# Raw-semaphore two-layer GNN kernel: mean aggregation with fused linear layers, hard-max attention and two layer norms

A Trainium2 kernel in raw Bass, reviewed for correctness before it was run.

## The reference

~~~python
import numpy as np
import jax
import jax.numpy as jnp
def _softmax(x, axis=-1):
    return jax.nn.softmax(x, axis=axis)
def _gelu(x):
    return jax.nn.gelu(x, approximate=True)
def _silu(x):
    return jax.nn.silu(x)
def _sigmoid(x):
    return jax.nn.sigmoid(x)
def _layernorm(x, axis=-1, eps=1e-05):
    m = jnp.mean(x, axis=axis, keepdims=True)
    v = jnp.var(x, axis=axis, keepdims=True)
    return (x - m) / jnp.sqrt(v + eps)
def _scatter_add(tgt, idx, src, axis=0):
    return tgt.at[idx].add(src)
def _segment_sum(src, seg, n):
    return jax.ops.segment_sum(src, seg, n)
kernel_name = 'mk_adj_resnorm_d2_adj_r2_3b7705'
def setup_inputs(seed: int=0):
    np.random.seed(seed)
    _w = jnp.asarray
    def _rec_inputs():
        import jax
        import jax.numpy as jnp
        _gk = jax.random.key(seed)
        x = -0.0002928 + 1 * jax.random.normal(jax.random.fold_in(_gk, 1), (4096, 256), jnp.float32)
        _a = jax.random.bernoulli(jax.random.fold_in(_gk, 2), 0.000488281, (4096, 4096))
        _a = jnp.logical_or(_a, jnp.swapaxes(_a, -1, -2))
        _a = jnp.logical_or(_a, jnp.eye(4096, dtype=bool))
        adj = _a.astype(jnp.int32)
        return (x, adj)
    x, adj = _rec_inputs()
    def _L0_gnn_setup():
        import jax, jax.numpy as jnp
        import numpy as np
        N, D_IN, D_OUT = (4096, 256, 256)
        key = jax.random.key(seed)
        ks = jax.random.split(key, 8)
        scale_in = 1.0 / np.sqrt(D_IN)
        scale_cat = 1.0 / np.sqrt(2 * D_OUT)
        return {'x': jax.random.normal(ks[0], (N, D_IN), dtype=jnp.float32), 'adj': jax.random.randint(ks[1], (N, N), 0, 2, dtype=jnp.int32), 'W_self': jax.random.uniform(ks[2], (D_IN, D_OUT), jnp.float32, -scale_in, scale_in), 'b_self': jax.random.uniform(ks[3], (D_OUT,), jnp.float32, -scale_in, scale_in), 'W_nb': jax.random.uniform(ks[4], (D_IN, D_OUT), jnp.float32, -scale_in, scale_in), 'b_nb': jax.random.uniform(ks[5], (D_OUT,), jnp.float32, -scale_in, scale_in), 'W_comb': jax.random.uniform(ks[6], (2 * D_OUT, D_OUT), jnp.float32, -scale_cat, scale_cat), 'b_comb': jax.random.uniform(ks[7], (D_OUT,), jnp.float32, -scale_cat, scale_cat)}
    _L0_gnn_all = _L0_gnn_setup()
    _L0_gnn_in = {k: v for k, v in _L0_gnn_all.items() if k in ('W_self', 'b_self', 'W_nb', 'b_nb', 'W_comb', 'b_comb')}
    del _L0_gnn_all
    def _L1_gnn_setup():
        import jax, jax.numpy as jnp
        import numpy as np
        N = 2048
        IN_FEAT = 256
        EMBED = 256
        HEADS = 8
        HEAD_DIM = EMBED // HEADS
        SCALING = HEAD_DIM ** (-0.5)
        key = jax.random.key(seed)
        ks = jax.random.split(key, 7)
        x = jax.random.normal(ks[0], (N, IN_FEAT), dtype=jnp.float32)
        adj = jax.random.randint(ks[1], (N, N), 0, 2, dtype=jnp.int32)
        s = 0.04
        WQ = jax.random.normal(ks[2], (EMBED, IN_FEAT), dtype=jnp.float32) * s
        WK = jax.random.normal(ks[3], (EMBED, IN_FEAT), dtype=jnp.float32) * s
        WV = jax.random.normal(ks[4], (EMBED, IN_FEAT), dtype=jnp.float32) * s
        we = jax.random.normal(ks[5], (1, HEAD_DIM), dtype=jnp.float32) * 0.1
        be = jnp.zeros((1,), dtype=jnp.float32)
        return {'x': x, 'adj': adj, 'WQ': WQ, 'WK': WK, 'WV': WV, 'we': we, 'be': be}
    _L1_gnn_all = _L1_gnn_setup()
    _L1_gnn_in = {k: v for k, v in _L1_gnn_all.items() if k in ('WQ', 'WK', 'WV', 'we', 'be')}
    del _L1_gnn_all
    return {'x': x, 'adj': adj, 'L0_gnn_W_self': _L0_gnn_in['W_self'], 'L0_gnn_b_self': _L0_gnn_in['b_self'], 'L0_gnn_W_nb': _L0_gnn_in['W_nb'], 'L0_gnn_b_nb': _L0_gnn_in['b_nb'], 'L0_gnn_W_comb': _L0_gnn_in['W_comb'], 'L0_gnn_b_comb': _L0_gnn_in['b_comb'], 'L1_gnn_WQ': _L1_gnn_in['WQ'], 'L1_gnn_WK': _L1_gnn_in['WK'], 'L1_gnn_WV': _L1_gnn_in['WV'], 'L1_gnn_we': _L1_gnn_in['we'], 'L1_gnn_be': _L1_gnn_in['be']}
def reference(x, adj, L0_gnn_W_self, L0_gnn_b_self, L0_gnn_W_nb, L0_gnn_b_nb, L0_gnn_W_comb, L0_gnn_b_comb, L1_gnn_WQ, L1_gnn_WK, L1_gnn_WV, L1_gnn_we, L1_gnn_be):
    import jax
    import jax.numpy as jnp
    def _L0_gnn_ref(x, adj, W_self, b_self, W_nb, b_nb, W_comb, b_comb):
        import jax, jax.numpy as jnp
        import numpy as np
        N, D_IN, D_OUT = (4096, 256, 256)
        mask = (adj > 0).astype(x.dtype)
        deg = jnp.sum(mask, axis=1, keepdims=True)
        agg = mask @ x / jnp.maximum(deg, 1.0)
        self_f = x @ W_self + b_self
        nb_f = agg @ W_nb + b_nb
        combined = jnp.concatenate([self_f, nb_f], axis=-1)
        out = combined @ W_comb + b_comb
        return jax.nn.relu(out)
    def _L1_gnn_ref(x, adj, WQ, WK, WV, we, be):
        import jax, jax.numpy as jnp
        import numpy as np
        N = 2048
        IN_FEAT = 256
        EMBED = 256
        HEADS = 8
        HEAD_DIM = EMBED // HEADS
        SCALING = HEAD_DIM ** (-0.5)
        n = x.shape[0]
        Q = (x @ WQ.T).reshape(n, HEADS, HEAD_DIM).transpose(1, 0, 2)
        K = (x @ WK.T).reshape(n, HEADS, HEAD_DIM).transpose(1, 0, 2)
        V = (x @ WV.T).reshape(n, HEADS, HEAD_DIM).transpose(1, 0, 2)
        energy = Q @ we.T + be
        attn = jnp.einsum('hqd,hkd->hqk', Q, K) * SCALING + energy
        attn = attn + jnp.where(adj > 0, 0.0, -jnp.inf)
        attn = jax.nn.softmax(attn, axis=-1)
        hard = (attn == jnp.max(attn, axis=-1, keepdims=True)).astype(jnp.float32) / HEADS
        out = jnp.einsum('hqk,hkd->hqd', hard, V)
        return out.transpose(1, 0, 2).reshape(n, EMBED)
    x = _layernorm(x + _L0_gnn_ref(x, adj, L0_gnn_W_self, L0_gnn_b_self, L0_gnn_W_nb, L0_gnn_b_nb, L0_gnn_W_comb, L0_gnn_b_comb), axis=-1)
    x = _layernorm(x + _L1_gnn_ref(x, adj, L1_gnn_WQ, L1_gnn_WK, L1_gnn_WV, L1_gnn_we, L1_gnn_be), axis=-1)
    return x
_drawn_inputs = setup_inputs
def setup_inputs(seed=0):
    import zlib
    import numpy as np
    out = dict(_drawn_inputs(seed))
    spreads = {}
    factors = {'L0_gnn_b_self': 4.718, 'L0_gnn_b_nb': 4.036, 'L0_gnn_b_comb': 2.672}
    for name, (base, spread) in spreads.items():
        noise = np.random.default_rng([zlib.crc32(name.encode()), seed]).standard_normal(out[name].shape)
        drawn = base * np.exp(spread * noise) if base else spread * noise
        out[name] = jnp.asarray(drawn.astype(out[name].dtype))
    for name, factor in factors.items():
        out[name] = (out[name] * factor).astype(out[name].dtype)
    return out
~~~

## The kernel

A first version; none has passed the check yet.

The kernel runs both graph layers in one block with hand-written semaphores. It folds `W_self`, `W_nb` and `W_comb` into one fused weight and bias. It then loops over 128-row tiles for masked aggregation, for linear plus layer norm plus Q/K/V, for per-head attention, and for the closing layer norm. Intermediates go through Internal DRAM tensors. Binary masks are transposed in bf16 on the tensor engine, while all contractions stay in fp32.

~~~python
from contextlib import ExitStack
import concourse.bass as bass
from concourse import mybir
ALU = mybir.AluOpType
ACT = mybir.ActivationFunctionType
F32 = mybir.dt.float32
I32 = mybir.dt.int32
BF16 = mybir.dt.bfloat16
AX_X = mybir.AxisListType.X
P = 128
N = 4096
D = 256
HEADS = 8
HD = D // HEADS
TILES = N // P
KC = D // P
SCALING = HD ** -0.5
EPS = 1e-5
BIG = 1e30
def gnn_kernel(nc, x, adj, W_self, b_self, W_nb, b_nb, W_comb, b_comb, WQ, WK, WV, we, be, out):
    ctx = ExitStack()
    with ctx:
        def sb(name, shape, dt=F32):
            return ctx.enter_context(nc.sbuf_tensor(name, shape, dt))
        def sem(name):
            return ctx.enter_context(nc.semaphore(name))
        def dram(name, shape, dt=F32):
            return nc.dram_tensor(name, shape, dt, kind="Internal").ap()
        bank = [ctx.enter_context(nc.psum_tensor(f"bank{i}", [P, 512], F32)) for i in range(8)]
        agg_d = dram("agg_d", [N, D])
        x1_d = dram("x1_d", [N, D])
        qT_d = dram("qT_d", [D, N])
        kT_d = dram("kT_d", [D, N])
        v_d = dram("v_d", [N, D])
        att_d = dram("att_d", [N, D])
        ident = sb("ident", [P, P])
        identb = sb("identb", [P, P], BF16)
        ones = sb("ones", [1, P])
        w_raw = sb("w_raw", [P, 5, KC, D])
        w_comb = sb("w_comb", [P, 2 * KC, D])
        b_col = sb("b_col", [P, 2, KC])
        bc_row = sb("bc_row", [1, D])
        w_t = sb("w_t", [P, 5, KC, D])
        w_fused = sb("w_fused", [P, 2 * KC, D])
        b_fused = sb("b_fused", [1, D])
        we_col = sb("we_col", [HD, 1])
        be_col = sb("be_col", [P, 1])
        s_const = sem("s_const")
        s_wload = sem("s_wload")
        s_wtr = sem("s_wtr")
        s_wtc = sem("s_wtc")
        s_fuse = sem("s_fuse")
        s_fusec = sem("s_fusec")
        x_all = sb("x_all", [P, TILES, D])
        adjt = sb("adjt", [P, N], I32)
        mask = sb("mask", [P, N], BF16)
        maskT = sb("maskT", [P, TILES, P])
        deg = sb("deg", [P, 4])
        agg_sb = sb("agg_sb", [P, D])
        s_xall = sem("s_xall")
        s_adj = sem("s_adj")
        s_mask = sem("s_mask")
        s_deg = sem("s_deg")
        s_mT = sem("s_mT")
        s_mTc = sem("s_mTc")
        s_agg = sem("s_agg")
        s_aggs = sem("s_aggs")
        s_aggst = sem("s_aggst")
        xa = sb("xa", [P, 2, D])
        xaT = sb("xaT", [P, 2 * KC, P])
        y = sb("y", [P, D])
        st = sb("st", [P, 12])
        x1 = sb("x1", [P, D])
        x1T = sb("x1T", [P, KC, P])
        qkT = sb("qkT", [P, 4, P])
        v_sb = sb("v_sb", [P, D])
        s_xa = sem("s_xa")
        s_xaT = sem("s_xaT")
        s_xaTc = sem("s_xaTc")
        s_lin = sem("s_lin")
        s_ln = sem("s_ln")
        s_sq = sem("s_sq")
        s_x1 = sem("s_x1")
        s_x1T = sem("s_x1T")
        s_x1Tc = sem("s_x1Tc")
        s_qkv = sem("s_qkv")
        s_qkvc = sem("s_qkvc")
        s_tst = sem("s_tst")
        kT_h = sb("kT_h", [HD, N])
        v_h = sb("v_h", [P, TILES, HD])
        qT_h = sb("qT_h", [HD, P])
        sc = sb("sc", [P, N])
        madd = sb("madd", [P, N], BF16)
        hard = sb("hard", [P, N], BF16)
        hardT = maskT
        en = sb("en", [P, 1])
        sm = sb("sm", [P, 8])
        o_sb = sb("o_sb", [P, HD])
        s_kv = sem("s_kv")
        s_aq = sem("s_aq")
        s_m2 = sem("s_m2")
        s_en = sem("s_en")
        s_sc = sem("s_sc")
        s_scc = sem("s_scc")
        s_smx = sem("s_smx")
        s_exp = sem("s_exp")
        s_hard = sem("s_hard")
        s_hT = sem("s_hT")
        s_hTc = sem("s_hTc")
        s_o = sem("s_o")
        s_oc = sem("s_oc")
        s_ost = sem("s_ost")
        s_fl = sem("s_fl")
        s_fln = sem("s_fln")
        s_fsq = sem("s_fsq")
        s_fy = sem("s_fy")
        s_fst = sem("s_fst")
        s_held = {k: sem(f"s_held_{k}") for k in ("sp", "pe", "dve", "act")}
        def hold(eng, name):
            eng.sem_inc(s_held[name], 1)
        block = ctx.enter_context(nc.Block())
        def prep_sync(sp):
            for i, w in enumerate((W_self, W_nb, WQ, WK, WV)):
                sp.dma_start(w_raw[:, i, :, :], w.rearrange("(c p) n -> p c n", p=P)).then_inc(s_wload, 16)
            sp.dma_start(w_comb[:, :, :], W_comb.rearrange("(c p) n -> p c n", p=P)).then_inc(s_wload, 16)
            with nc.allow_non_contiguous_dma("bias columns, 1 KB each"):
                sp.dma_start(b_col[:, 0, :], b_self.rearrange("(c p) -> p c", p=P)).then_inc(s_wload, 16)
                sp.dma_start(b_col[:, 1, :], b_nb.rearrange("(c p) -> p c", p=P)).then_inc(s_wload, 16)
                sp.dma_start(we_col[:, :], we.rearrange("a d -> d a")).then_inc(s_wload, 16)
            sp.dma_start(bc_row[:, :], b_comb.rearrange("(a n) -> a n", a=1)).then_inc(s_wload, 16)
            sp.dma_start(be_col[:, :], be.rearrange("(a n) -> a n", a=1).partition_broadcast(P) if False else be.rearrange("(a n) -> a n", a=1).broadcast_to([P, 1])).then_inc(s_wload, 16)
        WLOADS = 11 * 16
        def prep_gpsimd(pool):
            pool.memset(ident[:, :], 0.0).then_inc(s_const, 1)
            pool.memset(identb[:, :], 0.0).then_inc(s_const, 1)
            pool.memset(ones[:, :], 1.0).then_inc(s_const, 1)
            pool.wait_ge(s_const, 3)
            for m in (ident, identb):
                pool.affine_select(out=m[:, :], in_=m[:, :], compare_op=ALU.not_equal, fill=1.0, base=0,
                                   pattern=[[-1, P]], channel_multiplier=1).then_inc(s_const, 1)
        def prep_tensor(pe):
            pe.wait_ge(s_const, 5)
            pe.wait_ge(s_wload, WLOADS)
            for i in range(5):
                for r in range(KC):
                    for c in range(KC):
                        last = pe.transpose(bank[i][:, c * D + r * P:c * D + (r + 1) * P],
                                            w_raw[:, i, r, c * P:(c + 1) * P], ident[:, :])
                last.then_inc(s_wtr, 1)
            pe.wait_ge(s_wtc, 2)
            for half in range(2):
                for m in range(KC):
                    for k in range(KC):
                        last = pe.matmul(bank[5 + half][:, m * D:(m + 1) * D],
                                         w_t[:, half, k, m * P:(m + 1) * P], w_comb[:, half * KC + k, :],
                                         start=(k == 0), stop=(k == KC - 1))
            for half in range(2):
                for k in range(KC):
                    pe.matmul(bank[7][0:1, 0:D], b_col[:, half, k:k + 1], w_comb[:, half * KC + k, :],
                              start=(half + k == 0), stop=False)
            last = pe.matmul(bank[7][0:1, 0:D], ones[0:1, 0:1], bc_row[:, :], start=False, stop=True)
            last.then_inc(s_fuse, 1)
        def prep_vector(dve):
            for i in range(5):
                dve.wait_ge(s_wtr, i + 1)
                dve.tensor_copy(w_t[:, i, :, :].rearrange("p c n -> p (c n)"), bank[i][:, :]).then_inc(s_wtc, 1)
            dve.wait_ge(s_fuse, 1)
            for half in range(2):
                dve.tensor_copy(w_fused[:, half * KC:(half + 1) * KC, :].rearrange("p c n -> p (c n)"),
                                bank[5 + half][:, :]).then_inc(s_fusec, 1)
            dve.tensor_copy(b_fused[:, :], bank[7][0:1, 0:D]).then_inc(s_fusec, 1)
            dve.wait_ge(s_wtc, 5)
            dve.wait_ge(s_fusec, 3)
        def agg_sync(sp):
            sp.dma_start(x_all[:, :, :], x.rearrange("(t p) d -> p t d", p=P)).then_inc(s_xall, 16)
            with sp.Fori(0, TILES) as t:
                sp.dma_start(adjt[:, :], adj[bass.ds(t * P, P), :]).then_inc(s_adj, 16)
                sp.wait_ge(s_aggs, t + 1)
                hold(sp, "sp")
                sp.dma_start(agg_d[bass.ds(t * P, P), :], agg_sb[:, :]).then_inc(s_aggst, 16)
                sp.wait_ge(s_aggst, t * 16 + 16)
                hold(sp, "sp")
        def agg_vector(dve):
            with dve.Fori(0, TILES) as t:
                dve.wait_ge(s_adj, t * 16 + 16)
                dve.tensor_scalar(mask[:, :], adjt[:, :], 0.0, None, ALU.is_gt).then_inc(s_mask, 1)
                dve.wait_ge(s_mask, t + 1)
                dve.tensor_reduce(deg[:, 0:1], mask[:, :], AX_X, ALU.add).then_inc(s_deg, 1)
                dve.wait_ge(s_deg, t * 3 + 1)
                dve.tensor_scalar(deg[:, 1:2], deg[:, 0:1], 1.0, None, ALU.max).then_inc(s_deg, 1)
                dve.wait_ge(s_deg, t * 3 + 2)
                dve.reciprocal(deg[:, 2:3], deg[:, 1:2]).then_inc(s_deg, 1)
                for b in range(4):
                    dve.wait_ge(s_mT, t * 4 + (b + 1))
                    dve.tensor_copy(maskT[:, 8 * b:8 * b + 8, :].rearrange("p c r -> p (c r)"),
                                    bank[b][:, :].bitcast(BF16)).then_inc(s_mTc, 1)
                dve.wait_ge(s_agg, t + 1)
                dve.wait_ge(s_deg, t * 3 + 3)
                dve.tensor_scalar(agg_sb[:, :], bank[4][:, 0:D], deg[:, 2:3], None, ALU.mult).then_inc(s_aggs, 1)
        def agg_tensor(pe):
            pe.wait_ge(s_xall, 16)
            with pe.Fori(0, TILES) as t:
                pe.wait_ge(s_mask, t + 1)
                for b in range(4):
                    for c in range(8):
                        last = pe.transpose(bank[b][:, :].bitcast(BF16)[:, c * P:(c + 1) * P],
                                            mask[:, (8 * b + c) * P:(8 * b + c + 1) * P], identb[:, :])
                    last.then_inc(s_mT, 1)
                for b in range(4):
                    pe.wait_ge(s_mTc, t * 4 + (b + 1))
                    for c in range(8 * b, 8 * b + 8):
                        last = pe.matmul(bank[4][:, 0:D], maskT[:, c, :], x_all[:, c, :],
                                         start=(c == 0), stop=(c == TILES - 1))
                last.then_inc(s_agg, 1)
        def tail_sync(sp):
            with sp.Fori(0, TILES) as t:
                sp.dma_start(xa[:, 0, :], x[bass.ds(t * P, P), :]).then_inc(s_xa, 16)
                sp.dma_start(xa[:, 1, :], agg_d[bass.ds(t * P, P), :]).then_inc(s_xa, 16)
                sp.wait_ge(s_x1, t + 1)
                hold(sp, "sp")
                sp.dma_start(x1_d[bass.ds(t * P, P), :], x1[:, :]).then_inc(s_tst, 16)
                sp.wait_ge(s_qkvc, t * 2 + 2)
                hold(sp, "sp")
                sp.dma_start(qT_d.rearrange("(c p) n -> p c n", p=P)[:, :, bass.ds(t * P, P)], qkT[:, 0:2, :]).then_inc(s_tst, 16)
                sp.dma_start(kT_d.rearrange("(c p) n -> p c n", p=P)[:, :, bass.ds(t * P, P)], qkT[:, 2:4, :]).then_inc(s_tst, 16)
                sp.dma_start(v_d[bass.ds(t * P, P), :], v_sb[:, :]).then_inc(s_tst, 16)
                sp.wait_ge(s_tst, t * 64 + 64)
                hold(sp, "sp")
        def tail_tensor(pe):
            with pe.Fori(0, TILES) as t:
                pe.wait_ge(s_xa, t * 32 + 32)
                for i in range(2 * KC):
                    last = pe.transpose(bank[0][:, i * P:(i + 1) * P], xa[:, i // KC, (i % KC) * P:(i % KC + 1) * P], ident[:, :])
                last.then_inc(s_xaT, 1)
                pe.wait_ge(s_xaTc, t + 1)
                for i in range(2 * KC):
                    pe.matmul(bank[1][:, 0:D], xaT[:, i, :], w_fused[:, i, :], start=(i == 0), stop=False)
                pe.matmul(bank[1][:, 0:D], ones[:, :], b_fused[:, :], start=False, stop=True).then_inc(s_lin, 1)
                pe.wait_ge(s_x1, t + 1)
                for i in range(KC):
                    last = pe.transpose(bank[2][:, i * P:(i + 1) * P], x1[:, i * P:(i + 1) * P], ident[:, :])
                last.then_inc(s_x1T, 1)
                pe.wait_ge(s_x1Tc, t + 1)
                for j in range(4):
                    for k in range(KC):
                        pe.matmul(bank[3][:, j * P:(j + 1) * P], w_t[:, 2 + j // 2, k, (j % 2) * P:(j % 2 + 1) * P],
                                  x1T[:, k, :], start=(k == 0), stop=(k == KC - 1))
                for k in range(KC):
                    last = pe.matmul(bank[4][:, 0:D], x1T[:, k, :], w_t[:, 4, k, :], start=(k == 0), stop=(k == KC - 1))
                last.then_inc(s_qkv, 1)
        def tail_vector(dve):
            with dve.Fori(0, TILES) as t:
                dve.wait_ge(s_xaT, t + 1)
                dve.tensor_copy(xaT[:, :, :].rearrange("p c r -> p (c r)"), bank[0][:, :]).then_inc(s_xaTc, 1)
                dve.wait_ge(s_lin, t + 1)
                dve.scalar_tensor_tensor(y[:, :], bank[1][:, 0:D], 0.0, xa[:, 0, :], ALU.max, ALU.add).then_inc(s_ln, 1)
                dve.wait_ge(s_ln, t * 4 + 1)
                dve.bn_stats(st[:, 0:6], y[:, :]).then_inc(s_ln, 1)
                dve.wait_ge(s_ln, t * 4 + 2)
                hold(dve, "dve")
                dve.bn_aggr(st[:, 6:8], st[:, 0:6]).then_inc(s_ln, 1)
                dve.wait_ge(s_ln, t * 4 + 3)
                dve.tensor_scalar(st[:, 8:9], st[:, 7:8], EPS, None, ALU.add).then_inc(s_ln, 1)
                dve.wait_ge(s_sq, t * 2 + 1)
                dve.reciprocal(st[:, 10:11], st[:, 9:10]).then_inc(s_sq, 1)
                dve.wait_ge(s_sq, t * 2 + 2)
                dve.tensor_scalar(x1[:, :], y[:, :], st[:, 6:7], st[:, 10:11], ALU.subtract, ALU.mult).then_inc(s_x1, 1)
                dve.wait_ge(s_x1T, t + 1)
                dve.tensor_copy(x1T[:, :, :].rearrange("p c r -> p (c r)"), bank[2][:, 0:D]).then_inc(s_x1Tc, 1)
                dve.wait_ge(s_qkv, t + 1)
                dve.tensor_copy(qkT[:, :, :].rearrange("p c r -> p (c r)"), bank[3][:, :]).then_inc(s_qkvc, 1)
                dve.tensor_copy(v_sb[:, :], bank[4][:, 0:D]).then_inc(s_qkvc, 1)
        def tail_scalar(act):
            with act.Fori(0, TILES) as t:
                act.wait_ge(s_ln, t * 4 + 4)
                act.activation(st[:, 9:10], st[:, 8:9], ACT.Sqrt).then_inc(s_sq, 1)
        def att_sync(sp):
            with sp.Fori(0, HEADS) as h:
                sp.dma_start(kT_h[:, :], kT_d[bass.ds(h * HD, HD), :]).then_inc(s_kv, 16)
                with nc.allow_non_contiguous_dma("a head's 128-byte rows of V"):
                    sp.dma_start(v_h[:, :, :], v_d.rearrange("(t p) d -> p t d", p=P)[:, :, bass.ds(h * HD, HD)]).then_inc(s_kv, 16)
                with sp.Fori(0, TILES) as t:
                    n = h * TILES + t
                    sp.dma_start(adjt[:, :], adj[bass.ds(t * P, P), :]).then_inc(s_aq, 16)
                    sp.dma_start(qT_h[:, :], qT_d[bass.ds(h * HD, HD), bass.ds(t * P, P)]).then_inc(s_aq, 16)
                    sp.wait_ge(s_oc, n + 1)
                    hold(sp, "sp")
                    with nc.allow_non_contiguous_dma("a head's 128-byte rows"):
                        sp.dma_start(att_d[bass.ds(t * P, P), bass.ds(h * HD, HD)], o_sb[:, :]).then_inc(s_ost, 16)
                    sp.wait_ge(s_ost, n * 16 + 16)
                    hold(sp, "sp")
        def att_tensor(pe):
            with pe.Fori(0, HEADS) as h:
                pe.wait_ge(s_kv, h * 32 + 32)
                hold(pe, "pe")
                with pe.Fori(0, TILES) as t:
                    n = h * TILES + t
                    pe.wait_ge(s_aq, n * 32 + 32)
                    pe.matmul(bank[4][:, 0:1], qT_h[:, :], we_col[:, :], start=True, stop=True).then_inc(s_en, 1)
                    for c in range(8):
                        if c >= 4:
                            pe.wait_ge(s_scc, n * 8 + (c - 3))
                        pe.matmul(bank[c % 4][:, :], qT_h[:, :], kT_h[:, c * 512:(c + 1) * 512],
                                  start=True, stop=True).then_inc(s_sc, 1)
                    pe.wait_ge(s_hard, n + 1)
                    for b in range(4):
                        if b >= 2:
                            pe.wait_ge(s_hTc, n * 4 + (b - 1))
                        for c in range(8):
                            last = pe.transpose(bank[5 + b % 2][:, :].bitcast(BF16)[:, c * P:(c + 1) * P],
                                                hard[:, (8 * b + c) * P:(8 * b + c + 1) * P], identb[:, :])
                        last.then_inc(s_hT, 1)
                    pe.wait_ge(s_hTc, n * 4 + 4)
                    for c in range(TILES):
                        last = pe.matmul(bank[7][:, 0:HD], hardT[:, c, :], v_h[:, c, :],
                                         start=(c == 0), stop=(c == TILES - 1))
                    last.then_inc(s_o, 1)
        def att_vector(dve):
            with dve.Fori(0, HEADS) as h:
                with dve.Fori(0, TILES) as t:
                    n = h * TILES + t
                    dve.wait_ge(s_aq, n * 32 + 32)
                    dve.tensor_scalar(mask[:, :], adjt[:, :], 0.0, None, ALU.is_gt).then_inc(s_m2, 1)
                    dve.wait_ge(s_m2, n * 3 + 1)
                    dve.tensor_scalar(madd[:, :], mask[:, :], 1.0, BIG, ALU.subtract, ALU.mult).then_inc(s_m2, 1)
                    dve.wait_ge(s_en, n + 1)
                    dve.tensor_scalar(en[:, :], bank[4][:, 0:1], be_col[:, :], None, ALU.add).then_inc(s_m2, 1)
                    dve.wait_ge(s_m2, n * 3 + 3)
                    for c in range(8):
                        dve.wait_ge(s_sc, n * 8 + (c + 1))
                        dve.tensor_scalar(sc[:, c * 512:(c + 1) * 512], bank[c % 4][:, :], SCALING, en[:, :],
                                          ALU.mult, ALU.add).then_inc(s_scc, 1)
                    dve.wait_ge(s_scc, n * 8 + 8)
                    dve.tensor_tensor(sc[:, :], sc[:, :], madd[:, :], ALU.add).then_inc(s_smx, 1)
                    dve.wait_ge(s_smx, n * 6 + 1)
                    dve.tensor_reduce(sm[:, 0:1], sc[:, :], AX_X, ALU.max, negate=True).then_inc(s_smx, 1)
                    dve.wait_ge(s_exp, n + 1)
                    dve.reciprocal(sm[:, 2:3], sm[:, 1:2]).then_inc(s_smx, 1)
                    dve.wait_ge(s_smx, n * 6 + 3)
                    dve.tensor_scalar(sc[:, :], sc[:, :], sm[:, 2:3], None, ALU.mult).then_inc(s_smx, 1)
                    dve.wait_ge(s_smx, n * 6 + 4)
                    dve.tensor_reduce(sm[:, 3:4], sc[:, :], AX_X, ALU.max).then_inc(s_smx, 1)
                    dve.wait_ge(s_smx, n * 6 + 5)
                    dve.scalar_tensor_tensor(hard[:, :], sc[:, :], sm[:, 3:4], mask[:, :], ALU.is_equal, ALU.mult).then_inc(s_hard, 1)
                    dve.tensor_scalar(sm[:, 4:5], sm[:, 3:4], 1.0, None, ALU.mult).then_inc(s_smx, 1)
                    for b in range(4):
                        dve.wait_ge(s_hT, n * 4 + (b + 1))
                        dve.tensor_copy(hardT[:, 8 * b:8 * b + 8, :].rearrange("p c r -> p (c r)"),
                                        bank[5 + b % 2][:, :].bitcast(BF16)).then_inc(s_hTc, 1)
                    dve.wait_ge(s_o, n + 1)
                    dve.tensor_scalar(o_sb[:, :], bank[7][:, 0:HD], 1.0 / HEADS, None, ALU.mult).then_inc(s_oc, 1)
        def att_scalar(act):
            with act.Fori(0, HEADS) as h:
                with act.Fori(0, TILES) as t:
                    n = h * TILES + t
                    act.wait_ge(s_smx, n * 6 + 2)
                    act.activation(sc[:, :], sc[:, :], ACT.Exp, bias=sm[:, 0:1], accum_out=sm[:, 1:2]).then_inc(s_exp, 1)
        def fin_sync(sp):
            with sp.Fori(0, TILES) as t:
                sp.dma_start(xa[:, 0, :], x1_d[bass.ds(t * P, P), :]).then_inc(s_fl, 16)
                sp.dma_start(xa[:, 1, :], att_d[bass.ds(t * P, P), :]).then_inc(s_fl, 16)
                sp.wait_ge(s_fy, t + 1)
                hold(sp, "sp")
                sp.dma_start(out[bass.ds(t * P, P), :], x1[:, :]).then_inc(s_fst, 16)
                sp.wait_ge(s_fst, t * 16 + 16)
                hold(sp, "sp")
        def fin_vector(dve):
            with dve.Fori(0, TILES) as t:
                dve.wait_ge(s_fl, t * 32 + 32)
                dve.tensor_tensor(y[:, :], xa[:, 0, :], xa[:, 1, :], ALU.add).then_inc(s_fln, 1)
                dve.wait_ge(s_fln, t * 4 + 1)
                dve.bn_stats(st[:, 0:6], y[:, :]).then_inc(s_fln, 1)
                dve.wait_ge(s_fln, t * 4 + 2)
                hold(dve, "dve")
                dve.bn_aggr(st[:, 6:8], st[:, 0:6]).then_inc(s_fln, 1)
                dve.wait_ge(s_fln, t * 4 + 3)
                dve.tensor_scalar(st[:, 8:9], st[:, 7:8], EPS, None, ALU.add).then_inc(s_fln, 1)
                dve.wait_ge(s_fsq, t * 2 + 1)
                dve.reciprocal(st[:, 10:11], st[:, 9:10]).then_inc(s_fsq, 1)
                dve.wait_ge(s_fsq, t * 2 + 2)
                dve.tensor_scalar(x1[:, :], y[:, :], st[:, 6:7], st[:, 10:11], ALU.subtract, ALU.mult).then_inc(s_fy, 1)
        def fin_scalar(act):
            with act.Fori(0, TILES) as t:
                act.wait_ge(s_fln, t * 4 + 4)
                act.activation(st[:, 9:10], st[:, 8:9], ACT.Sqrt).then_inc(s_fsq, 1)
        @block.sync
        def _(sp):
            prep_sync(sp)
            agg_sync(sp)
            tail_sync(sp)
            att_sync(sp)
            fin_sync(sp)
        @block.gpsimd
        def _(pool):
            prep_gpsimd(pool)
        @block.tensor
        def _(pe):
            prep_tensor(pe)
            agg_tensor(pe)
            pe.wait_ge(s_fusec, 3)
            pe.wait_ge(s_wtc, 5)
            tail_tensor(pe)
            att_tensor(pe)
        @block.vector
        def _(dve):
            prep_vector(dve)
            agg_vector(dve)
            tail_vector(dve)
            att_vector(dve)
            fin_vector(dve)
        @block.scalar
        def _(act):
            tail_scalar(act)
            att_scalar(act)
            fin_scalar(act)
_INS = ['x', 'adj', 'L0_gnn_W_self', 'L0_gnn_b_self', 'L0_gnn_W_nb', 'L0_gnn_b_nb', 'L0_gnn_W_comb', 'L0_gnn_b_comb',
        'L1_gnn_WQ', 'L1_gnn_WK', 'L1_gnn_WV', 'L1_gnn_we', 'L1_gnn_be']
def kernel(**inputs):
    import numpy as _np
    import concourse.bacc as _bacc
    from concourse import mybir as _mybir
    from concourse.bass_utils import run_bass_kernel_spmd as _run
    nc = _bacc.Bacc("TRN2", target_bir_lowering=False, num_devices=1)
    arrays, args = {}, []
    for name in _INS:
        a = _np.ascontiguousarray(inputs[name])
        arrays[f"in_{name}"] = a
        args.append(nc.dram_tensor(f"in_{name}", a.shape, _mybir.dt.from_np(a.dtype), kind="ExternalInput").ap())
    args.append(nc.dram_tensor("out_0", (N, D), _mybir.dt.float32, kind="ExternalOutput").ap())
    gnn_kernel(nc, *args)
    return _run(nc, [arrays], core_ids=[0]).results[0]["out_0"]
~~~

## The check

The check is the build for the chip, then a run in the instruction-level simulator with its race detector on. The run must end, and the outputs must be finite and agree with the reference within bounds. The ways it can end:

A. it passes
B. a data race: two accesses to the same memory (SBUF, PSUM or DRAM) that nothing orders, a PSUM bank conflict among them
C. a semaphore race: a wait that different increments can meet, or an increment or clear that is not ordered with a wait and can change what the wait sees
D. deadlock or hang: instructions wait on each other for ever, whether the build finds the cycle, the simulator stops, or the run times out
E. NaN or inf turns up in an output or on the way
F. wrong values: finite, but they differ from the reference by more than the check allows
G. a read of memory that was never written or still holds another tile's data, or an access out of bounds
H. the build refuses the kernel: no space, an operand or instruction that the hardware rules do not allow, or a check of the builder such as low-precision accumulation
I. the chip stops the program with an error

## The review, before the run

**Space.** The large per-partition SBUF items are `x_all` 32 KiB, four 16 KiB tiles (`adjt`, `maskT`, `kT_h`, `sc`), three 8 KiB bf16 tiles, and `w_raw` and `w_t` at 10 KiB each. The total is about 167 KiB, under the roughly 208 KiB that the Trainium skill's SBUF page calls usable. Eight [128, 512] fp32 banks fill PSUM exactly. About 50 semaphores are used.

**Prep.**
- Eleven loads share `s_wload`, and `WLOADS = 11 * 16` waits for all of them.
- `w_t[q, i, c, r*128+p]` equals W[r*128+p, c*128+q], so the fused product is W @ W_comb half by half.
- PE waits only for `s_wtc` 2 here. It reuses banks 0–4 after `s_mask`, which DVE raises after its own `dve.wait_ge(s_wtc, 5)`. That reuse is ordered.

**Aggregation.**
- `s_deg` rises 3 per trip and is waited at 3t+1, 3t+2 and 3t+3. `s_mT` and `s_mTc` rise 4 per trip.
- `agg_sb`, `deg`, bank 4 and `adjt` all close through `s_aggs` → SP → `s_aggst` → the next `s_adj`.
- `maskT` is rewritten only after `s_agg`.
- Eight bf16 transposes of 128 columns fill one 2 KiB bank with aligned pairs.

**Tail.**
- `s_ln` rises 4 per trip, and ACT waits for 4t+4.
- `s_sq` is raised by both ACT and DVE, which looks like a semaphore race. ACT's next increment needs `s_ln` at 4t+8, after DVE has waited for 2t+2, so each value has one possible source.
- `s_tst` receives four stores, 64 per trip, and is waited in full before `xa`, `x1`, `qkT` or `v_sb` can change.
- Bank 3 holds four groups one after another. A later start clears only bits, not finished data, as the Trainium skill's PSUM page states.

**Attention.**
- `s_smx` receives add, negated max, reciprocal, scale, max and the `sm[:, 4:5]` copy: 6 per trip, matching `n * 6`. `s_m2` is 3 and `s_scc` is 8.
- For c=4, PE waits for 8n+1, so bank 0 is empty. For c=7 it waits for 8n+4, bank 3. The next trip is covered by `s_hard`.
- Banks 5 and 6 alternate. b=2 waits for 4n+1 and b=3 for 4n+2.
- `kT_h`, `v_h`, `qT_h` and `adjt` reload only after `s_oc`, which follows PE's last matmul through `s_o`.
- `o_sb` is covered by `s_ost`. `s_aq` reaches 8192 at most.
- The alias `hardT = maskT` is safe, because the aggregation readers have finished and `s_o` guards each later trip.

**Same-engine dependencies.** The Trainium skill's VectorE page says program order does not make a read-after-write safe. Each DVE result read by DVE has a wait: mask, madd, deg, y, st, en, sc and sm.

**Final norm.** Counts match the tail. The last store is waited through `s_fst`.

**Deadlock.** SP's loads start each trip, and every later wait refers to work of that trip or an earlier one. No cycle was found.

**Reads before write.** Every Internal DRAM tensor is fully stored and waited for before its first load. `ones`, both identities, `be_col` and `we_col` are covered by `s_const` and `s_wload`.

**Numerics.**
- `(mask - 1) * BIG` gives 0 or about -1e30, so the exponential is 0 and never NaN. The maximum element keeps the sum at 1 or more.
- The maximum element sees exactly zero before Exp. Equality against the reduced maximum is exact, and the mask multiply keeps it binary.
- Scores stay fp32 with a spread near 0.4, and there are about five candidates per row. Over 32768 rows, errors near 1e-6 should flip well under one argmax.
- `bn_aggr` gives the population variance the reference uses.

**Least trust.** The operand forms the builder must accept deserve it: `.bitcast(BF16)` on fp32 PSUM, `broadcast_to([P, 1])`, a mixed immediate and pointer in `tensor_scalar`, slices using two loop registers, and register waits with and without `hold`. Second is the exact-equality argmax.

Chances: A 56%, B 9%, C 5%, D 4%, E 2%, F 8%, G 3%, H 11%, I 2%.

Forecast: A.

## The result

The version passed the check.

## Why

The build finished, the run ended, and the outputs matched. One passing run is shown and no variant. What follows is read from the code, and every slip below is not run.

**Shared DMA semaphores.** `s_tst` collects four stores per trip, `s_xa`, `s_aq`, `s_kv` and `s_fl` two loads each, and `s_wload` eleven loads. Each wait on one of them is for the full sum, as in `sp.wait_ge(s_tst, t * 64 + 64)`. The DMAs of one trip or head may be in flight together, but SP starts none of the next trip or head on a semaphore before the earlier ones on it have landed and their data has been used. A wait for `t * 64 + 48` on `s_tst` could be met by parts of all four stores. After the last tail trip nothing would then order that trip's stores to `kT_d` and `v_d` before SP's first loads from them.

**One gate per attention trip.** `sp.wait_ge(s_oc, n + 1)` follows DVE's read of bank 7. That read follows PE's last matmul through `s_o`. So `adjt`, `qT_h` and, at a new head, `kT_h` and `v_h` have no reader left when SP reloads them. `s_ost` guards `o_sb`. PE's next write to banks 4 and 7 is also behind this gate, because it waits on `s_aq`.

**PSUM rotation.** For c=4, PE waits for `s_scc` 8n+1, which means bank 0 has been read. For c=7 it waits for 8n+4, which means bank 3 has been read. With `c - 4` in place of `c - 3`, PE could write a bank that DVE is still reading. Banks 5 and 6 alternate, and `n * 4 + (b - 1)` requires the first copy before b=2 and the second before b=3.

**Counting on `s_smx`.** DVE raises it six times per trip, and every wait uses `n * 6`. The sixth increment comes from `dve.tensor_scalar(sm[:, 4:5], sm[:, 3:4], 1.0, ...)`, whose result nothing reads. Without that line, five increments remain after the first trip (n=0). In the second trip the `sc` + `madd` addition raises the count to 6, and DVE then waits for 7. The next increment stands after that wait in DVE's own code, so the kernel would hang.

**Two writers on `s_sq`.** ACT raises it to 2t+1. DVE waits for that, raises it to 2t+2, and waits again. ACT's next Sqrt needs `s_ln` at 4t+8, which DVE reaches only after that second wait. Each value therefore has one source, and `s_fsq` has the same shape.

**DVE reading its own results.** Each such read has a wait, for example `s_m2` 3n+3 before `en` and `madd` are used, and `s_scc` 8n+8 before the whole row of `sc` is used.

**Numbers.** `(mask - 1) * BIG` is 0 for kept entries and about -1e30 for the rest. An infinite `BIG` would give 0 · inf, a NaN, on every kept entry. The negated row maximum is Exp's bias, so the maximum element is exactly zero before Exp. The maximum in `sm[:, 3:4]` comes from the same stored `sc` that `is_equal` reads, so every row has at least one match.

**Not settled.** The result gives no margin, so how many argmax choices differ from the reference is unknown. The `s_held` increments are never waited for, and no run leaves them out. The evidence does not show what they do or whether they are needed.

## On a chip

The hard attention compares normalised Exp results with `ALU.is_equal`, so a small difference between the simulator's and the chip's Exp, or between their fp32 matmul sums, can change which near-tied key wins. The simulator pass does not say how often that would happen. This rests on the code; no chip run is shown.

## The review in hindsight

The forecast was right. The deciding step was counting increments per trip on the semaphores most likely to mislead. The review found six on `s_smx` including the `sm[:, 4:5]` copy, and two writers on `s_sq` with one possible source for each value.

Three places were weaker than they read. "`be_col` and `we_col` are covered by `s_const` and `s_wload`" skips a link. Only PE waits on `s_wload`, while DVE is the reader of `be_col`. DVE is ordered through `dve.wait_ge(s_wtr, i + 1)`, because PE raises `s_wtr` after its own load wait.

The estimate "should flip well under one argmax" gives a spread and an error size but no worked probability. It also omits the error of Exp itself, which the equality test sees. The pass agrees with the conclusion without proving the estimate.

The `hold` calls appear only in the list of operand forms, and the review never asks what their increments order. The operand forms at the top of its least-trust list were accepted by the build.

## What to carry to other kernels

In a kernel with hand-written semaphores inside loops, write down the increments per trip and check that every wait uses that stride; an instruction with an unused result may be there only to complete the count. When several DMAs share a semaphore, wait for the full sum of all of them, and check that no later increment can change what that wait sees. When two engines raise one semaphore, show that each wait can be met by only one set of increments.
